# ScalarE issue order and DMA queue choice around the second layer's weight loading and folding, with the matching handles in the first-layer unit code

A Trainium2 kernel in Tile, reviewed for correctness before it was run.

## The reference

~~~python
import numpy as np
import jax
import jax.numpy as jnp
def _softmax(x, axis=-1):
    return jax.nn.softmax(x, axis=axis)
def _gelu(x):
    return jax.nn.gelu(x, approximate=True)
def _silu(x):
    return jax.nn.silu(x)
def _sigmoid(x):
    return jax.nn.sigmoid(x)
def _layernorm(x, axis=-1, eps=1e-05):
    m = jnp.mean(x, axis=axis, keepdims=True)
    v = jnp.var(x, axis=axis, keepdims=True)
    return (x - m) / jnp.sqrt(v + eps)
def _scatter_add(tgt, idx, src, axis=0):
    return tgt.at[idx].add(src)
def _segment_sum(src, seg, n):
    return jax.ops.segment_sum(src, seg, n)
kernel_name = 'mk_prb_d2_jaxref_r4_11d51d'
def setup_inputs(seed: int=0):
    np.random.seed(seed)
    _w = jnp.asarray
    def _L0_attn_setup():
        import jax, jax.numpy as jnp
        import numpy as np
        DIM_Q = 256
        DIM_K = 256
        DIM_V = 256
        OUT_DIM = 256
        B, N = (4, 512)
        def _layer_norm(h, gamma, beta, eps=1e-05):
            mu = jnp.mean(h, axis=-1, keepdims=True)
            var = jnp.mean(jnp.square(h - mu), axis=-1, keepdims=True)
            return (h - mu) * jax.lax.rsqrt(var + eps) * gamma + beta
        key = jax.random.key(seed)
        ks = jax.random.split(key, 8)
        s_in = 1.0 / np.sqrt(DIM_Q)
        s_v = 1.0 / np.sqrt(DIM_V)
        return {'x': jax.random.normal(ks[0], (B, N, DIM_Q), dtype=jnp.float32), 'Wq': jax.random.normal(ks[1], (DIM_Q, DIM_K), dtype=jnp.float32) * s_in, 'Wk': jax.random.normal(ks[2], (DIM_Q, DIM_K), dtype=jnp.float32) * s_in, 'Wv': jax.random.normal(ks[3], (DIM_Q, DIM_V), dtype=jnp.float32) * s_in, 'Wfc': jax.random.normal(ks[4], (DIM_V, OUT_DIM), dtype=jnp.float32) * s_v, 'bfc': jax.random.normal(ks[5], (OUT_DIM,), dtype=jnp.float32) * 0.02, 'gamma': jnp.ones((DIM_V,), dtype=jnp.float32), 'beta': jnp.zeros((DIM_V,), dtype=jnp.float32)}
    _L0_attn_in = _L0_attn_setup()
    def _L0_ffn_setup():
        import jax, jax.numpy as jnp
        import numpy as np
        HIDDEN = 256
        INTER = 1024
        key = jax.random.key(seed)
        k1, k2, k3, k4, k5 = jax.random.split(key, 5)
        hidden_states = jax.random.normal(k1, (4, 512, HIDDEN), dtype=jnp.float32)
        W1 = jax.random.normal(k2, (HIDDEN, INTER), dtype=jnp.float32) * (1.0 / np.sqrt(HIDDEN))
        b1 = jax.random.normal(k3, (INTER,), dtype=jnp.float32) * 0.02
        W2 = jax.random.normal(k4, (INTER, HIDDEN), dtype=jnp.float32) * (1.0 / np.sqrt(INTER))
        b2 = jax.random.normal(k5, (HIDDEN,), dtype=jnp.float32) * 0.02
        return {'hidden_states': hidden_states, 'W1': W1, 'b1': b1, 'W2': W2, 'b2': b2}
    _L0_ffn_in = _L0_ffn_setup()
    def _L1_attn_setup():
        import jax, jax.numpy as jnp
        import numpy as np
        GROUP = 64
        MAX_REL = 32
        def _silu(x):
            return x * jax.nn.sigmoid(x)
        def _ln(x, w, b, eps=1e-05):
            m = x.mean(-1, keepdims=True)
            v = ((x - m) ** 2).mean(-1, keepdims=True)
            return (x - m) / jnp.sqrt(v + eps) * w + b
        def _rope(x):
            n, d = (x.shape[-2], x.shape[-1])
            half = d // 2
            pos = jnp.arange(n, dtype=x.dtype)
            inv_freq = 10000.0 ** (-jnp.arange(half, dtype=x.dtype) / half)
            sinusoid = pos[:, None] * inv_freq[None, :]
            sin, cos = (jnp.sin(sinusoid), jnp.cos(sinusoid))
            x1, x2 = (x[..., :half], x[..., half:])
            return jnp.concatenate([x1 * cos - x2 * sin, x2 * cos + x1 * sin], axis=-1)
        key = jax.random.key(seed)
        ks = jax.random.split(key, 8)
        B, N, D, QK, H = (4, 1024, 256, 64, 512)
        s = 0.02
        return {'x': jax.random.normal(ks[0], (B, N, D), dtype=jnp.float32), 'ln1_w': jnp.ones((D,), jnp.float32), 'ln1_b': jnp.zeros((D,), jnp.float32), 'Wqk': jax.random.normal(ks[1], (QK, D), jnp.float32) * s, 'bqk': jnp.zeros((QK,), jnp.float32), 'Wv': jax.random.normal(ks[2], (H, D), jnp.float32) * s, 'bv': jnp.zeros((H,), jnp.float32), 'Wg': jax.random.normal(ks[3], (H, D), jnp.float32) * s, 'bg': jnp.zeros((H,), jnp.float32), 'Wo': jax.random.normal(ks[4], (D, H), jnp.float32) * s, 'bo': jnp.zeros((D,), jnp.float32), 'ln2_w': jnp.ones((D,), jnp.float32), 'ln2_b': jnp.zeros((D,), jnp.float32), 'gamma': jax.random.normal(ks[5], (4, QK), jnp.float32) * 0.02, 'beta': jnp.zeros((4, QK), jnp.float32), 'pos_emb': jax.random.normal(ks[6], (2 * MAX_REL + 1,), jnp.float32)}
    _L1_attn_in = _L1_attn_setup()
    def _L1_ffn_setup():
        import jax, jax.numpy as jnp
        import numpy as np
        DIM = 256
        HID = 512
        E = 8
        K = 2
        R = 16
        B_, S_ = (2, 256)
        def _lora_in(xf, W, b, A, B):
            base = jnp.einsum('td,ehd->teh', xf, W)
            low = jnp.einsum('ter,ehr->teh', jnp.einsum('td,erd->ter', xf, A), B)
            return base + low + b
        def _lora_out(g, W, b, A, B):
            base = jnp.einsum('teh,edh->ted', g, W)
            low = jnp.einsum('ter,edr->ted', jnp.einsum('teh,erh->ter', g, A), B)
            return base + low + b
        key = jax.random.key(seed)
        ks = jax.random.split(key, 14)
        n = lambda k, shape, scale: jax.random.normal(k, shape, jnp.float32) * scale
        inp = {'x': jax.random.normal(ks[0], (B_, S_, DIM), jnp.float32), 'Wg': n(ks[1], (E, DIM), DIM ** (-0.5)), 'W1': n(ks[2], (E, HID, DIM), DIM ** (-0.5)), 'b1': jnp.zeros((E, HID), jnp.float32), 'A1': n(ks[3], (E, R, DIM), DIM ** (-0.5)), 'B1': n(ks[4], (E, HID, R), 0.01), 'W2': n(ks[5], (E, DIM, HID), HID ** (-0.5)), 'b2': jnp.zeros((E, DIM), jnp.float32), 'A2': n(ks[6], (E, R, HID), HID ** (-0.5)), 'B2': n(ks[7], (E, DIM, R), 0.01), 'W3': n(ks[8], (E, HID, DIM), DIM ** (-0.5)), 'b3': jnp.zeros((E, HID), jnp.float32), 'A3': n(ks[9], (E, R, DIM), DIM ** (-0.5)), 'B3': n(ks[10], (E, HID, R), 0.01)}
        return inp
    _L1_ffn_in = _L1_ffn_setup()
    _d = {'L0_attn_x': _L0_attn_in['x'], 'L0_attn_Wq': _L0_attn_in['Wq'], 'L0_attn_Wk': _L0_attn_in['Wk'], 'L0_attn_Wv': _L0_attn_in['Wv'], 'L0_attn_Wfc': _L0_attn_in['Wfc'], 'L0_attn_bfc': _L0_attn_in['bfc'], 'L0_attn_gamma': _L0_attn_in['gamma'], 'L0_attn_beta': _L0_attn_in['beta'], 'L0_ffn_W1': _L0_ffn_in['W1'], 'L0_ffn_b1': _L0_ffn_in['b1'], 'L0_ffn_W2': _L0_ffn_in['W2'], 'L0_ffn_b2': _L0_ffn_in['b2'], 'L1_attn_ln1_w': _L1_attn_in['ln1_w'], 'L1_attn_ln1_b': _L1_attn_in['ln1_b'], 'L1_attn_Wqk': _L1_attn_in['Wqk'], 'L1_attn_bqk': _L1_attn_in['bqk'], 'L1_attn_Wv': _L1_attn_in['Wv'], 'L1_attn_bv': _L1_attn_in['bv'], 'L1_attn_Wg': _L1_attn_in['Wg'], 'L1_attn_bg': _L1_attn_in['bg'], 'L1_attn_Wo': _L1_attn_in['Wo'], 'L1_attn_bo': _L1_attn_in['bo'], 'L1_attn_ln2_w': _L1_attn_in['ln2_w'], 'L1_attn_ln2_b': _L1_attn_in['ln2_b'], 'L1_attn_gamma': _L1_attn_in['gamma'], 'L1_attn_beta': _L1_attn_in['beta'], 'L1_attn_pos_emb': _L1_attn_in['pos_emb'], 'L1_ffn_Wg': _L1_ffn_in['Wg'], 'L1_ffn_W1': _L1_ffn_in['W1'], 'L1_ffn_b1': _L1_ffn_in['b1'], 'L1_ffn_A1': _L1_ffn_in['A1'], 'L1_ffn_B1': _L1_ffn_in['B1'], 'L1_ffn_W2': _L1_ffn_in['W2'], 'L1_ffn_b2': _L1_ffn_in['b2'], 'L1_ffn_A2': _L1_ffn_in['A2'], 'L1_ffn_B2': _L1_ffn_in['B2'], 'L1_ffn_W3': _L1_ffn_in['W3'], 'L1_ffn_b3': _L1_ffn_in['b3'], 'L1_ffn_A3': _L1_ffn_in['A3'], 'L1_ffn_B3': _L1_ffn_in['B3']}
    _x0 = _d['L0_attn_x']
    _d['L0_attn_x'] = jax.random.normal(jax.random.fold_in(jax.random.key(seed), 1), (4, 1024, 256), dtype=_x0.dtype)
    del _x0
    return _d
def reference(L0_attn_x, L0_attn_Wq, L0_attn_Wk, L0_attn_Wv, L0_attn_Wfc, L0_attn_bfc, L0_attn_gamma, L0_attn_beta, L0_ffn_W1, L0_ffn_b1, L0_ffn_W2, L0_ffn_b2, L1_attn_ln1_w, L1_attn_ln1_b, L1_attn_Wqk, L1_attn_bqk, L1_attn_Wv, L1_attn_bv, L1_attn_Wg, L1_attn_bg, L1_attn_Wo, L1_attn_bo, L1_attn_ln2_w, L1_attn_ln2_b, L1_attn_gamma, L1_attn_beta, L1_attn_pos_emb, L1_ffn_Wg, L1_ffn_W1, L1_ffn_b1, L1_ffn_A1, L1_ffn_B1, L1_ffn_W2, L1_ffn_b2, L1_ffn_A2, L1_ffn_B2, L1_ffn_W3, L1_ffn_b3, L1_ffn_A3, L1_ffn_B3):
    def _L0_attn_ref(x, Wq, Wk, Wv, Wfc, bfc, gamma, beta):
        import jax, jax.numpy as jnp
        import numpy as np
        DIM_Q = 256
        DIM_K = 256
        DIM_V = 256
        OUT_DIM = 256
        B, N = (4, 512)
        def _layer_norm(h, gamma, beta, eps=1e-05):
            mu = jnp.mean(h, axis=-1, keepdims=True)
            var = jnp.mean(jnp.square(h - mu), axis=-1, keepdims=True)
            return (h - mu) * jax.lax.rsqrt(var + eps) * gamma + beta
        q = jnp.einsum('bnd,dk->bnk', x, Wq)
        k = jnp.einsum('bnd,dk->bnk', x, Wk)
        v = jnp.einsum('bnd,dv->bnv', x, Wv)
        scale = 1.0 / np.sqrt(DIM_K)
        scores = jnp.einsum('bnk,bmk->bnm', q, k) * scale
        n = x.shape[1]
        causal = jnp.tril(jnp.ones((n, n), dtype=bool))
        scores = jnp.where(causal, scores, -jnp.inf)
        att = jax.nn.softmax(scores, axis=-1)
        out = jnp.einsum('bnm,bmv->bnv', att, v)
        out = _layer_norm(out + v, gamma, beta)
        return jnp.einsum('bnv,vo->bno', out, Wfc) + bfc
    def _L0_ffn_ref(hidden_states, W1, b1, W2, b2):
        import jax, jax.numpy as jnp
        import numpy as np
        HIDDEN = 256
        INTER = 1024
        h = jax.nn.relu(jnp.einsum('bsh,hi->bsi', hidden_states, W1) + b1)
        return jnp.einsum('bsi,ih->bsh', h, W2) + b2
    def _L1_attn_ref(x, ln1_w, ln1_b, Wqk, bqk, Wv, bv, Wg, bg, Wo, bo, ln2_w, ln2_b, gamma, beta, pos_emb):
        import jax, jax.numpy as jnp
        import numpy as np
        GROUP = 64
        MAX_REL = 32
        def _silu(x):
            return x * jax.nn.sigmoid(x)
        def _ln(x, w, b, eps=1e-05):
            m = x.mean(-1, keepdims=True)
            v = ((x - m) ** 2).mean(-1, keepdims=True)
            return (x - m) / jnp.sqrt(v + eps) * w + b
        def _rope(x):
            n, d = (x.shape[-2], x.shape[-1])
            half = d // 2
            pos = jnp.arange(n, dtype=x.dtype)
            inv_freq = 10000.0 ** (-jnp.arange(half, dtype=x.dtype) / half)
            sinusoid = pos[:, None] * inv_freq[None, :]
            sin, cos = (jnp.sin(sinusoid), jnp.cos(sinusoid))
            x1, x2 = (x[..., :half], x[..., half:])
            return jnp.concatenate([x1 * cos - x2 * sin, x2 * cos + x1 * sin], axis=-1)
        b, n, d = x.shape
        G = GROUP
        x = _ln(x, ln1_w, ln1_b)
        qk = _silu(x @ Wqk.T + bqk)
        v = _silu(x @ Wv.T + bv)
        heads = qk[..., None, :] * gamma + beta
        quad_q, lin_q, quad_k, lin_k = (heads[..., i, :] for i in range(4))
        quad_q, lin_q, quad_k, lin_k = map(_rope, (quad_q, lin_q, quad_k, lin_k))
        g = n // G
        rs = lambda t: t.reshape(b, g, G, t.shape[-1])
        qq, lq, qkk, lk, vg = map(rs, (quad_q, lin_q, quad_k, lin_k, v))
        idx = jnp.arange(G)
        dist = jnp.clip(jnp.abs(idx[:, None] - idx[None, :]), 0, MAX_REL)
        bias = pos_emb[dist]
        quad_att = jnp.einsum('bgid,bgjd->bgij', qq, qkk) / G + bias
        attn = jax.nn.relu(quad_att) ** 2
        quad_out = jnp.einsum('bgij,bgje->bgie', attn, vg)
        lin_kv = jnp.einsum('bgnd,bgne->bde', lk, vg) / n
        lin_out = jnp.einsum('bgnd,bde->bgne', lq, lin_kv)
        qo = quad_out.reshape(b, n, -1)
        lo = lin_out.reshape(b, n, -1)
        gate = _silu(x @ Wg.T + bg)
        out = gate * (qo + lo)
        out = out @ Wo.T + bo
        return _ln(out, ln2_w, ln2_b)
    def _L1_ffn_ref(x, Wg, W1, b1, A1, B1, W2, b2, A2, B2, W3, b3, A3, B3):
        import jax, jax.numpy as jnp
        import numpy as np
        DIM = 256
        HID = 512
        E = 8
        K = 2
        R = 16
        B_, S_ = (2, 256)
        def _lora_in(xf, W, b, A, B):
            base = jnp.einsum('td,ehd->teh', xf, W)
            low = jnp.einsum('ter,ehr->teh', jnp.einsum('td,erd->ter', xf, A), B)
            return base + low + b
        def _lora_out(g, W, b, A, B):
            base = jnp.einsum('teh,edh->ted', g, W)
            low = jnp.einsum('ter,edr->ted', jnp.einsum('teh,erh->ter', g, A), B)
            return base + low + b
        orig_shape = x.shape
        xf = x.reshape(-1, x.shape[-1])
        scores = jax.nn.softmax(xf @ Wg.T, axis=-1)
        expert_weights, expert_indices = jax.lax.top_k(scores, K)
        expert_weights = expert_weights / expert_weights.sum(-1, keepdims=True)
        gates = (jax.nn.one_hot(expert_indices, E, dtype=xf.dtype) * expert_weights[..., None]).sum(axis=1)
        h1 = _lora_in(xf, W1, b1, A1, B1)
        h3 = _lora_in(xf, W3, b3, A3, B3)
        g = jax.nn.silu(h1) * h3
        y_e = _lora_out(g, W2, b2, A2, B2)
        y = jnp.einsum('te,ted->td', gates, y_e)
        return y.reshape(orig_shape)
    x = L0_attn_x
    xn = _layernorm(x, axis=-1)
    x = x + _L0_attn_ref(xn, L0_attn_Wq, L0_attn_Wk, L0_attn_Wv, L0_attn_Wfc, L0_attn_bfc, L0_attn_gamma, L0_attn_beta) + _L0_ffn_ref(xn, L0_ffn_W1, L0_ffn_b1, L0_ffn_W2, L0_ffn_b2)
    xn = _layernorm(x, axis=-1)
    x = x + _L1_attn_ref(xn, L1_attn_ln1_w, L1_attn_ln1_b, L1_attn_Wqk, L1_attn_bqk, L1_attn_Wv, L1_attn_bv, L1_attn_Wg, L1_attn_bg, L1_attn_Wo, L1_attn_bo, L1_attn_ln2_w, L1_attn_ln2_b, L1_attn_gamma, L1_attn_beta, L1_attn_pos_emb) + _L1_ffn_ref(xn, L1_ffn_Wg, L1_ffn_W1, L1_ffn_b1, L1_ffn_A1, L1_ffn_B1, L1_ffn_W2, L1_ffn_b2, L1_ffn_A2, L1_ffn_B2, L1_ffn_W3, L1_ffn_b3, L1_ffn_A3, L1_ffn_B3)
    return x
_drawn_inputs = setup_inputs
def setup_inputs(seed=0):
    import zlib
    import numpy as np
    out = dict(_drawn_inputs(seed))
    spreads = {'L0_attn_gamma': (1.0, 0.2),
     'L0_attn_beta': (0.0, 0.1),
     'L1_attn_ln1_w': (1.0, 0.2),
     'L1_attn_ln1_b': (0.0, 0.1),
     'L1_attn_bqk': (0.0, 2.0),
     'L1_attn_bv': (0.0, 0.1),
     'L1_attn_bg': (0.0, 0.1),
     'L1_attn_bo': (0.0, 0.8),
     'L1_attn_ln2_w': (1.0, 0.2),
     'L1_attn_ln2_b': (0.0, 0.275),
     'L1_attn_beta': (0.0, 2.0),
     'L1_ffn_b1': (0.0, 0.328),
     'L1_ffn_b2': (0.0, 0.368),
     'L1_ffn_b3': (0.0, 0.352)}
    factors = {'L0_ffn_b1': 3.359,
     'L1_attn_Wqk': 48.499,
     'L1_attn_gamma': 45.801,
     'L1_ffn_A1': 5.904,
     'L1_ffn_B1': 5.857,
     'L1_ffn_A2': 6.156,
     'L1_ffn_B2': 6.155,
     'L1_ffn_A3': 6.221,
     'L1_ffn_B3': 6.161,
     'L1_attn_pos_emb': 6.132}
    for name, (base, spread) in spreads.items():
        noise = np.random.default_rng([zlib.crc32(name.encode()), seed]).standard_normal(out[name].shape)
        drawn = base * np.exp(spread * noise) if base else spread * noise
        out[name] = jnp.asarray(drawn.astype(out[name].dtype))
    for name, factor in factors.items():
        out[name] = (out[name] * factor).astype(out[name].dtype)
    return out
~~~

## The kernel before

This version passed the check below.

Parts that the change does not touch are left out, as marked.

~~~python
from contextlib import ExitStack
import concourse.bass as bass
import concourse.tile as tile
from concourse import mybir
from concourse.bass import ts
from concourse.masks import make_identity
from concourse._compat import with_exitstack
F32 = mybir.dt.float32
AF = mybir.ActivationFunctionType
ALU = mybir.AluOpType
AX = mybir.AxisListType
I32 = mybir.dt.int32
PSUM = bass.MemoryType.PSUM
DRAM = bass.MemoryType.DRAM
P = 128
B, N, D = 4, 1024, 256
NT = N // P
DC = D // P
INTER = 1024
IC = INTER // P
QK, H1, G = 64, 512, 64
HC = H1 // P
E, HID, R = 8, 512, 16
EC = HID // P
EPS = 1e-5
FAR = -1e30
COLS, _n = {}, 0
for _name, _w in (("b1", IC), ("gamma", DC), ("beta", DC), ("ln1_w", DC), ("ln1_b", DC),
                  ("bg", HC), ("eb1", E * EC), ("eb3", E * EC)):
    COLS[_name] = (_n, _w)
    _n += _w
NCOLS = _n
ROWS, _n = {}, 0
for _name, _w in (("bfc", D), ("b2", D), ("bqk", QK), ("bv", H1), ("bo", D), ("ln2_w", D),
                  ("ln2_b", D), ("gamma", 4 * QK), ("beta", 4 * QK)):
    ROWS[_name] = (_n, _w)
    _n += _w
NROWS = _n
EWN = 2 * DC * HID + EC * D
EW1, EW3, EB1, EB3, W13 = 0, DC * HID, 2 * DC * HID, 2 * DC * HID + EC, 2 * DC * HID + 2 * EC
EB2, W2B = EC * D, EC * D + D
LN_ = D + HID
TB = 256
RS = B * N + TB
NPAIR = 2 * B * N
NBLK = NPAIR // TB + E - 1
NSURE = NPAIR // TB + E // 2
BT = B * NT
@with_exitstack
def block_kernel(ctx: ExitStack, tc: tile.TileContext, x, wq, wk, wv, wfc, w1, w2, wqk, wvl, wg,
                 wo, wr, ew, el, eb2, cols, rows, rope, posb, out):
    nc = tc.nc
    pers = ctx.enter_context(tc.tile_pool(name="pers", bufs=1))
    small = ctx.enter_context(tc.tile_pool(name="small", bufs=3))
    NP = NT // 2
    nc.scalar.add_instruction(mybir.InstLoadActFuncSet(name=nc.get_next_instruction_name(), act_func_set_id=6))
    xs = []
    for b in range(B):
        xb = pers.tile([P, NT, D], F32, name=f"x{b}")
        xs.append(xb)
    landed = mybir.DependencyInfo(mybir.DependencyClass.Sync, mybir.DependencyReason.DATA)
    def load_x(b, p, n=1, after=None):
        tt = slice(2 * p, 2 * (p + n))
        w = nc.sync.dma_start(out=xs[b][:, tt, :], in_=x[b].rearrange("(t p) d -> p t d", p=P)[:, tt, :])
        if after is not None:
            tc.add_manual_dep(w.ins, after.name, landed, reason="what is needed first goes first")
    def weight(pool, src, shape, name, eng=nc.sync):
        w = pool.tile(shape, F32, name=name)
        eng.dma_start(out=w, in_=src)
        return w
    colt = pers.tile([P, NCOLS], F32, name="colt")
    RE = ROWS["bqk"][0]
    rowt = pers.tile([P, NROWS - RE], F32, name="rowt")
    def col(name, i=0):
        n = COLS[name][0] + i
        return colt[:, n : n + 1]
# ... lines 77 to 79 left out
    ident = pers.tile([P, P], F32, name="ident")
    make_identity(nc, ident)
    epst = pers.tile([P, 1], F32, name="epst")
    nc.vector.memset(epst, EPS)
    causal = pers.tile([P, P], F32, name="causal")
# ... lines 85 to 87 left out
    revi = pers.tile([P, E], F32, name="revi")
    base = pers.tile([P, E], F32, name="base")
# ... lines 90 to 92 left out
    ones = pers.tile([P, P], F32, name="ones")
    nc.gpsimd.memset(ones, 1.0)
    upper = pers.tile([P, P], F32, name="upper")
# ... lines 96 to 98 left out
    blkn = pers.tile([P, NBLK], F32, name="blkn")
    nc.gpsimd.iota(blkn, pattern=[[1, NBLK]], base=0, channel_multiplier=0,
                   allow_small_or_imprecise_dtypes=True)
    step = pers.tile([P, B * N // TB], F32, name="step")
    nc.gpsimd.iota(step, pattern=[[TB, B * N // TB]], base=0, channel_multiplier=0,
                   allow_small_or_imprecise_dtypes=True)
    zero = pers.tile([P, D], F32, name="zero")
    nc.gpsimd.memset(zero, 0.0)
    fold = pers.tile([P, 2, QK], F32, name="fold")
    oh1 = pers.tile([P, BT, E], F32, name="oh1")
    oh2 = pers.tile([P, BT, E], F32, name="oh2")
    rank = pers.tile([P, BT, E], F32, name="rank")
    seen = pers.tile([P, BT + 1, E], F32, name="seen")
    nc.gpsimd.memset(seen[:, 0, :], 0.0)
    gate1 = pers.tile([P, BT], F32, name="gate1")
    gate2 = pers.tile([P, BT], F32, name="gate2")
    inv1 = pers.tile([P, BT], F32, name="inv1")
    qk = pers.tile([P, BT, QK], F32, name="qk")
    mean1 = pers.tile([P, BT, 2], F32, name="mean1")
    rstd12 = pers.tile([P, BT], F32, name="rstd12")
    put1 = pers.tile([P, BT], I32, name="put1")
    put2 = pers.tile([P, BT], I32, name="put2")
    slot1 = pers.tile([P, BT], I32, name="slot1")
    slot2 = pers.tile([P, BT], I32, name="slot2")
    etab = pers.tile([P, NBLK], I32, name="etab")
    rtab = pers.tile([P, NBLK], I32, name="rtab")
    ztab = pers.tile([P, E], I32, name="ztab")
    live = pers.tile([P, 1], I32, name="live")
    dram = ctx.enter_context(tc.tile_pool(name="dram", bufs=1, space=DRAM))
    wm13 = dram.tile([E, P, W13], F32, name="wm13")
    wm2 = dram.tile([E, P, W2B], F32, name="wm2")
    xg = dram.tile([E * RS, D], F32, name="xg")
    yg = dram.tile([NBLK * TB, D], F32, name="yg")
    xld = [dram.tile([P, DC, N], F32, name=f"xld{b}") for b in range(B)]
    def stats(src, mv, t, tag="st"):
        st = small.tile([P, 6], F32, tag=tag, name="st")
        w = nc.vector.bn_stats(st, src)
        nc.vector.bn_aggr(mv[:, t, :], st)
        return w.ins
    def rsqrt(dst, var, scale=1.0):
        nc.scalar.activation(dst, var, AF.Ln, bias=epst, scale=scale)
        nc.scalar.activation(dst, dst, AF.Exp, scale=-0.5)
    def rsqrt_by_steps(var, n):
        v = small.tile([P, n], F32, tag="nv", name="v")
        nc.vector.tensor_scalar(v, var, EPS, None, ALU.add)
        i = small.tile([P, n], I32, tag="ni", name="i")
        nc.vector.tensor_scalar(i, v.bitcast(I32), 1, None, ALU.logical_shift_right)
        y = small.tile([P, n], F32, tag="ny", name="y")
        nc.vector.tensor_scalar(y.bitcast(I32), i, -1.0, float(0x5F3759DF), ALU.mult, ALU.add)
        d = small.tile([P, n], F32, tag="nd", name="d")
# ... lines 149 to 153 left out
    def rstd_of(var, tag, n=NT):
        rstd = small.tile([P, n], F32, tag=tag, name="rstd")
        rsqrt(rstd, var)
        return rstd
    def normalise(dst, src, mv, rstd, t):
        nc.vector.tensor_scalar(dst, src, mv[:, t, 0:1], rstd[:, t : t + 1], ALU.subtract, ALU.mult)
    sent = []
    def sends(w):
        tc.declare_no_dep(w.ins, group="sent", reason="rows differ")
        tc.add_to_no_dep_group("sent", w.ins)
        sent.append(w.ins)
    l1w = ctx.enter_context(tc.tile_pool(name="l1w", bufs=1))
    wqr_s = l1w.tile([P, DC, QK + E], F32, name="wqr_s")
    wvl_s = l1w.tile([P, DC, H1], F32, name="wvl_s")
    wg_s = l1w.tile([P, DC, H1], F32, name="wg_s")
    wo_s = l1w.tile([P, HC, D], F32, name="wo_s")
    rope_s = l1w.tile([P, NT, QK], F32, name="rope_s")
    posb_s = l1w.tile([P, P], F32, name="posb_s")
    bg_s = l1w.tile([P, HC], F32, name="bg_s")
    hg_s = l1w.tile([P, 2, 4, QK], F32, name="hg_s")
    hb_s = l1w.tile([P, 2, 4, QK], F32, name="hb_s")
    xl0 = l1w.tile([P, DC, N], F32, name="xl0")
    with ExitStack() as l0:
        wp = l0.enter_context(tc.tile_pool(name="l0w", bufs=1))
        p_sc = l0.enter_context(tc.tile_pool(name="p_sc", bufs=2, space=PSUM))
        p_mm = l0.enter_context(tc.tile_pool(name="p_mm", bufs=4, space=PSUM))
        qk_s = wp.tile([P, DC, D], F32, name="qk_s")
        vo_s = wp.tile([P, DC, 2, D], F32, name="vo_s")
        bias0 = wp.tile([P, D], F32, name="bias0")
        def bank(shape, name):
            return p_mm.tile(shape, F32, tag="mm", name=name)
        act = l0.enter_context(tc.tile_pool(name="l0a", bufs=2))
        w1_s = wp.tile([P, DC, INTER], F32, name="w1_s")
        w2_s = wp.tile([P, IC, D], F32, name="w2_s")
        wa = act.tile([P, 3, DC, D], F32, tag="wt", name="wa")
        wb = act.tile([P, 3, DC, D], F32, tag="wt", name="wb")
        wq_s, wk_s, wv_s = wa[:, 0], wa[:, 1], wa[:, 2]
        wfc_s, wqT, wkT = wb[:, 0], wb[:, 1], wb[:, 2]
        wvT = act.tile([P, DC, D], F32, tag="lt", name="wvT", bufs=1)
        early = act.tile([P, 3 * D], F32, tag="att", name="early", bufs=3)
        nc.scalar.dma_start(out=wq_s, in_=wq)
        load_x(0, 0)
        nc.sync.dma_start(out=wk_s, in_=wk)
        load_x(0, 1)
        nc.sync.dma_start(out=colt, in_=cols)
        def held(after, out, in_):
            w = nc.sync.dma_start(out=out, in_=in_)
            tc.add_manual_dep(w.ins, after.name, landed, reason="what is needed first goes first")
        def loads(after):
# ... lines 203 to 209 left out
        def turned(src):
            pt = bank([P, DC, D], "pt")
            for c in range(DC):
                for k in range(DC):
                    nc.tensor.transpose(pt[:, k, ts(c, P)], src[:, c, ts(k, P)], ident)
            return pt
        def product(aT, w):
            pm = bank([P, DC, D], "pm")
# ... lines 218 to 222 left out
        def fuse_scores():
            loads(first.stats)
            fuse_scores.q = nc.vector.tensor_scalar(wqT, turned(wq_s), D ** -0.5, None, ALU.mult).ins
            fuse_scores.k = nc.scalar.copy(wkT, turned(wk_s)).ins
            fuse_scores.qk = nc.vector.tensor_copy(qk_s, product(wqT, wkT)).ins
        def fuse_values():
            vm = small.tile([P, DC], F32, tag="vm", name="vm", bufs=1)
            with tc.issue_after(fuse_scores.qk):
                nc.vector.tensor_reduce(vm, wv_s, AX.X, ALU.add)
            nc.vector.tensor_scalar(vm, vm, 1.0 / D, None, ALU.mult)
            nc.vector.tensor_tensor(vo_s[:, :, 0, :], wv_s, vm.unsqueeze(2).to_broadcast([P, DC, D]), ALU.subtract)
            pt = turned(vo_s[:, :, 0, :])
            for k in range(DC):
                fuse_values.last = nc.scalar.mul(wvT[:, k, :], pt[:, k, :], col("gamma", k)).ins
            nc.vector.tensor_copy(vo_s[:, :, 1, :], product(wvT, wfc_s))
            bb = early[:, 2 * D :].rearrange("p (k n) -> p k n", k=DC)
            for k in range(DC):
                nc.gpsimd.tensor_copy(bb[:, k, :], col("beta", k).to_broadcast([P, P]))
            pm = bank([P, D], "pm")
            for k in range(DC):
# ... lines 243 to 245 left out
        def second(after):
            def load(eng, **k):
                tc.add_manual_dep(eng.dma_start(**k).ins, after.name, landed, reason="what is needed first goes first")
            load_x(1, 0, NP, after)
            raw = act.tile([P, DC, QK], F32, tag="sq", name="raw", bufs=1)
            load(nc.sync, out=raw, in_=wqk)
            load(nc.sync, out=wqr_s[:, :, QK:], in_=wr)
            load(nc.sync, out=rowt, in_=rows[RE:].partition_broadcast(P))
            load(nc.sync, out=wvl_s, in_=wvl)
            load(nc.sync, out=wg_s, in_=wg)
            load(nc.sync, out=wo_s, in_=wo)
            load(nc.sync, out=rope_s, in_=rope)
            load(nc.scalar, out=yg[NSURE * TB :, :].rearrange("(k p) d -> p k d", p=P),
                 in_=zero.unsqueeze(1).to_broadcast([P, (NBLK - NSURE) * TB // P, D]))
            nc.gpsimd.memset(posb_s, FAR)
            for g in range(P // G):
                load(nc.sync, out=posb_s[ts(g, G), ts(g, G)], in_=posb)
            for name, at in (("eb1", EB1), ("eb3", EB3)):
                nb = COLS[name][0]
                load(nc.sync, out=wm13[:, :, at : at + EC].rearrange("e p m -> p e m"),
                     in_=cols[:, nb : nb + E * EC].rearrange("p (e m) -> p e m", e=E))
            for e in range(E):
                load(nc.sync, out=wm2[e, :, EB2:], in_=eb2[e].partition_broadcast(P))
            return raw
        def fold_second(raw):
            bb = act.tile([P, DC, P], F32, tag="zT", name="bb")
            for c in range(DC):
                nc.gpsimd.tensor_copy(bb[:, c, :], col("ln1_b", c).to_broadcast([P, P]))
            for w, name, n in ((raw, "bqk", QK), (wvl_s, "bv", H1)):
                pm = bank([P, n], "pm")
# ... lines 276 to 279 left out
            for m in range(HC):
                for c in range(DC):
                    nc.tensor.matmul(pm[:, m : m + 1], wg_s[:, c, ts(m, P)], col("ln1_b", c),
                                     start=(c == 0), stop=(c == DC - 1))
            n = COLS["bg"][0]
            nc.vector.tensor_tensor(bg_s, pm, colt[:, n : n + HC], ALU.add)
            with tc.issue_after(fuse_values.last):
                for c in range(DC):
                    nc.scalar.mul(wqr_s[:, c, 0:QK], raw[:, c, :], col("ln1_w", c))
                    nc.scalar.mul(wvl_s[:, c, :], wvl_s[:, c, :], col("ln1_w", c))
                    nc.scalar.mul(wg_s[:, c, :], wg_s[:, c, :], col("ln1_w", c))
            for dst, name in ((hg_s, "gamma"), (hb_s, "beta")):
                src = row(name).rearrange("p (i d) -> p i d", i=4)
                nc.gpsimd.tensor_copy(dst[:, 1], src)
# ... lines 294 to 298 left out
        def merge(u, after):
            e, c = u // DC, u % DC
            if c == 0:
                lt = act.tile([96, LN_], F32, tag="lt", name="lt", bufs=1)
                for k in range(3):
                    w = nc.sync.dma_start(out=lt[32 * k : 32 * k + R, :], in_=el[e][:, k * LN_ : (k + 1) * LN_])
                    tc.add_manual_dep(w.ins, after.name, landed, reason="what is needed first goes first")
                merge.lt = lt
            lt = merge.lt
            wt = act.tile([P, 3, HID], F32, tag="wt", name="wt")
            w = nc.sync.dma_start(out=wt, in_=ew[e].rearrange("p (k c w) -> p k c w", k=3, c=DC)[:, :, c, :])
            tc.add_manual_dep(w.ins, after.name, landed, reason="what is needed first goes first")
            f1, f3, f2 = lt[0:R, :], lt[32 : 32 + R, :], lt[64 : 64 + R, :]
            def multiply():
                pab, pc = (p_sc.tile([P, 2, HID], F32, tag="sc", name=n) for n in ("pab", "pc"))
# ... lines 314 to 319 left out
                for k, p in enumerate((pa, pb, pc.rearrange("p i d -> p (i d)"))):
                    nc.vector.tensor_tensor(wt[:, k, :], p, wt[:, k, :], ALU.add)
                nc.sync.dma_start(
                    out=wm13[e, :, 0:EB1].rearrange("p (k c w) -> p k c w", k=2, c=DC)[:, :, c, :], in_=wt[:, 0:2, :])
                nc.sync.dma_start(out=wm2[e, :, ts(c, HID)], in_=wt[:, 2, :])
            return multiply
        xns, xnTs = {}, {}
        def first(u):
            b, p = divmod(u, NP)
            xb = xs[b]
            mv = small.tile([P, 2, 2], F32, tag="mv0", name="mv")
# ... lines 331 to 333 left out
            xn = xns[u] = act.tile([P, 2, D], F32, tag="xn", name="xn", bufs=7)
            for i in range(2):
                normalise(xn[:, i, :], xb[:, 2 * p + i, :], mv, rstd, i)
        def first_turn(u):
            pt = bank([P, DC, 2 * P], "pt")
            for i in range(2):
                for c in range(DC):
                    nc.tensor.transpose(pt[:, c, ts(i, P)], xns[u][:, i, ts(c, P)], ident)
            xnT = xnTs[u] = act.tile([P, DC, 2 * P], F32, tag="xnT", name="xnT", bufs=6)
            first_turn.copy = nc.scalar.copy(xnT, pt).ins
        def add_bias(u):
            b, p = divmod(u, NP)
# ... lines 346 to 348 left out
        def queries(u):
# ... lines 350 to 354 left out
            qT = act.tile([P, DC, 2 * P], F32, tag="qT", name="qT")
            qTs[u] = nc.scalar.copy(qT, pm).ins
            return qT
        def scores(u, qT):
            b, p = divmod(u, NP)
            atts = []
            for i in range(2):
                t = 2 * p + i
                n = (t + 1) * P
                sc = p_sc.tile([P, N], F32, tag="sc", name="sc")
# ... lines 365 to 370 left out
                nmax = small.tile([P, 1], F32, tag="nmax", name="nmax")
                nc.vector.tensor_reduce(nmax, sc[:, :n], AX.X, ALU.max, negate=True)
                att = act.tile([P, N], F32, tag="att", name="att", bufs=3)
                rsum = small.tile([P, 1], F32, tag="rsum", name="rsum")
                nc.scalar.activation(att[:, :n], sc[:, :n], AF.Exp, bias=nmax, accum_out=rsum)
                rinv = small.tile([P, 1], F32, tag="rinv", name="rinv")
                nc.vector.reciprocal(rinv, rsum)
# ... lines 378 to 380 left out
        def hidden(u, hT, ms):
            for m2 in ms:
# ... lines 383 to 387 left out
                for j in range(2):
                    nc.scalar.activation(hT[:, 2 * m2 + j, :], pm[:, j, :], AF.Relu, bias=col("b1", 2 * m2 + j))
        def turns(u, i, atts, attT):
            t = 2 * (u % NP) + i
            for j0 in range(0, t + 1, 4):
                js = min(4, t + 1 - j0)
                pt = bank([P, 4, P], "pt")
                for j in range(js):
                    nc.tensor.transpose(pt[:, j, :], atts[i][:, ts(j0 + j, P)], ident)
                copy = nc.vector.tensor_copy if i else nc.scalar.copy
                copy(attT[:, j0 : j0 + js, ts(i, P)], pt[:, 0:js, :])
        def weighted(u, attT):
            b, p = divmod(u, NP)
            pz = bank([P, DC, 2 * P], "pz")
            last = 2 * p + 1
            for c in range(DC):
                for j in range(last + 1):
                    q0 = P if j == last else 0
                    nc.tensor.matmul(pz[:, c, q0:], xns[b * NP + j // 2][:, j % 2, ts(c, P)],
                                     attT[:, j, q0:], start=(j == 0), stop=(j == last))
            zT = act.tile([P, DC, 2 * P], F32, tag="zT", name="zT")
            nc.vector.tensor_tensor(zT, pz, xnTs[u], ALU.add)
            return zT
        xrs = {}
        def finish(u, hT, zT):
            b, p = divmod(u, NP)
            po = bank([P, 2, D], "po")
            for i in range(2):
                n = b * NT + 2 * p + i
                xt = xs[b][:, 2 * p + i, :]
                for m in range(IC):
                    nc.tensor.matmul(po[:, i, :], hT[:, m, ts(i, P)], w2_s[:, m, :],
                                     start=(m == 0), stop=(m == IC - 1))
                pv = bank([P, 2, D], "pv")
                for c in range(DC):
                    nc.tensor.matmul(pv, zT[:, c, ts(i, P)], vo_s[:, c, :, :],
                                     start=(c == 0), stop=(c == DC - 1))
                nc.vector.tensor_tensor(xt, po[:, i, :], xt, ALU.add)
                sq = act.tile([P, D], F32, tag="sq", name="sq", bufs=1)
                var = small.tile([P, 1], F32, tag="var", name="var")
                nc.scalar.activation(sq, pv[:, 0, :], AF.Square, accum_out=var)
                rs = small.tile([P, 1], F32, tag="rs", name="rs")
                rsqrt(rs, var, 1.0 / D)
                nc.vector.scalar_tensor_tensor(xt, pv[:, 1, :], rs, xt, ALU.mult, ALU.add)
                stats(xt, mean1, n)
        def norms(u):
            b, p = divmod(u, NP)
            n = b * NT + 2 * p
            var = mean1[:, n : n + 2, 1]
            rs = rstd_of(var, "rstd1", 2)
            var2 = small.tile([P, 2], F32, tag="var2", name="var2")
            nc.vector.tensor_tensor(var2, var, rs, ALU.mult)
            nc.vector.tensor_tensor(var2, var2, rs, ALU.mult)
            rs2 = rstd_of(var2, "rstd2", 2)
            nc.vector.tensor_tensor(rs, rs, rs2, ALU.mult)
            nc.vector.scalar_tensor_tensor(inv1[:, n : n + 2], var2, EPS, rs2, ALU.add, ALU.mult)
            xl = act.tile([P, 2, D], F32, tag="xl", name="xl", bufs=1)
# ... lines 445 to 447 left out
            xr = xrs[u] = act.tile([P, 2, D], F32, tag="xr", name="xr", bufs=5)
            for i in range(2):
                nc.scalar.mul(xr[:, i, :], xl[:, i, :], inv1[:, n + i : n + i + 1])
            both = xs[b][:, 2 * p : 2 * p + 2, :]
            nc.gpsimd.tensor_tensor(both, both, row("ln2_b").unsqueeze(1).to_broadcast([P, 2, D]), ALU.add)
            return xl
        def norms_turn(u, xl):
            b, p = divmod(u, NP)
            pt = bank([P, DC, 2 * P], "pt")
            for i in range(2):
                for c in range(DC):
                    nc.tensor.transpose(pt[:, c, ts(i, P)], xl[:, i, ts(c, P)], ident)
            if b == 0:
                xlT = xl0[:, :, ts(p, 2 * P)]
            else:
                xlT = act.tile([P, DC, 2 * P], F32, tag="xlT", name="xlT")
            nc.scalar.copy(xlT, pt)
            if b:
                nc.sync.dma_start(out=xld[b][:, :, ts(p, 2 * P)], in_=xlT)
            return xlT
        def logits(u, xlT, lg):
# ... lines 469 to 478 left out
        def route(b, lg):
            bt = ts(b, NT)
            every = [P, NT, E]
            def largest(lg, oh):
                m = small.tile([P, NT], F32, tag="m", name="m", bufs=4)
# ... lines 484 to 486 left out
                top = small.tile([P, NT], F32, tag="top", name="top")
# ... lines 488 to 491 left out
            lg2 = small.tile(every, F32, tag="lg2", name="lg2", bufs=2)
            nc.vector.scalar_tensor_tensor(lg2, oh1[:, bt, :], FAR, lg, ALU.mult, ALU.add)
            m2 = largest(lg2, oh2[:, bt, :])
            gb = small.tile([P, NT], F32, tag="gb", name="gb")
            nc.vector.tensor_tensor(gb, m2, m1, ALU.subtract)
            nc.vector.tensor_tensor(gb, gb, inv1[:, bt], ALU.mult)
            route.exp = nc.scalar.activation(gb, gb, AF.Exp).ins
            both = small.tile(every, F32, tag="both", name="both", bufs=2)
            nc.vector.tensor_tensor(both, oh1[:, bt, :], oh2[:, bt, :], ALU.add)
# ... lines 501 to 504 left out
        def send(b, both, gb):
# ... lines 506 to 511 left out
            where = small.tile(every, F32, tag="where", name="where", bufs=2)
            nc.vector.tensor_tensor(where, rank[:, bt, :], base.unsqueeze(1).to_broadcast(every), ALU.add)
            for oh, put in ((oh1, put1), (oh2, put2)):
                at = small.tile(every, F32, tag="at", name="at", bufs=2)
                nc.vector.tensor_tensor(at, oh[:, bt, :], where, ALU.mult)
                fs = small.tile([P, NT], F32, tag="fs", name="fs")
                nc.vector.tensor_reduce(fs, at, AX.X, ALU.add)
                nc.vector.tensor_copy(put[:, bt], fs)
            ga = small.tile([P, NT], F32, tag="ga", name="ga")
# ... lines 521 to 529 left out
        U = B * NP
        first(0)
        fuse_scores()
        first_turn(0)
        with tc.issue_after(fuse_scores.qk), tc.issue_after(first_turn.copy):
            first(1)
        qT = queries(0)
# ... lines 537 to 539 left out
        for u in range(U):
            b, p = divmod(u, NP)
            if p == 0:
                lg = small.tile([P, NT, E], F32, tag="lg", name="lg", bufs=2)
# ... lines 544 to 549 left out
            hT = act.tile([P, IC, 2 * P], F32, tag="hT", name="hT", bufs=1)
            if u == 0:
                hidden(u, hT, range(IC // 4))
            attT = act.tile([P, NT, 2 * P], F32, tag="attT", name="attT", bufs=1)
# ... lines 554 to 561 left out
            if u == 0:
                fuse_values()
            multiply = merge(u, qTs[u])
            if u + 1 < U:
# ... lines 566 to 580 left out
            if u + 1 == U:
                multiply()
            finish(u, hT, zT)
            if u + 1 < U:
                multiply()
# ... lines 586 to 593 left out
    p_a = ctx.enter_context(tc.tile_pool(name="p_a", bufs=2, space=PSUM))
    p_b = ctx.enter_context(tc.tile_pool(name="p_b", bufs=2, space=PSUM))
    p_c = ctx.enter_context(tc.tile_pool(name="p_c", bufs=2, space=PSUM))
    p_d = ctx.enter_context(tc.tile_pool(name="p_d", bufs=2, space=PSUM))
    with ExitStack() as l1:
        def table():
            pn = p_a.tile([P, E], F32, tag="a", name="pn")
            nc.tensor.matmul(pn, ones, seen[:, BT, :], start=True, stop=True)
            count = small.tile([P, E], F32, tag="count", name="count", bufs=1)
            nc.vector.tensor_copy(count, pn)
            tail = small.tile([P, E], F32, tag="tail", name="tail", bufs=1)
            nc.vector.tensor_tensor(tail, count, base, ALU.add)
            nc.vector.tensor_copy(ztab, tail)
            for e in range(E):
                r = nc.sync.value_load(ztab[0:1, e : e + 1], min_val=e * RS, max_val=e * RS + B * N)
                sends(nc.sync.dma_start(out=xg[bass.ds(r, TB), :].rearrange("(k p) d -> p k d", p=P), in_=zero.unsqueeze(1).to_broadcast([P, TB // P, D])))
            ns = B * N // TB
            more = tb.tile([P, E, ns], F32, tag="more", name="more")
            nc.vector.tensor_tensor(more, count.unsqueeze(2).to_broadcast([P, E, ns]),
                                    step.unsqueeze(1).to_broadcast([P, E, ns]), ALU.is_gt)
            nblk = small.tile([P, E], F32, tag="nblk", name="nblk", bufs=1)
            nc.vector.tensor_reduce(nblk, more, AX.X, ALU.add)
            upto = small.tile([P, E + 1], F32, tag="upto", name="upto", bufs=1)
# ... lines 617 to 621 left out
            past = tb.tile(by, F32, tag="past", name="past")
            nc.vector.tensor_tensor(past, blkn.unsqueeze(2).to_broadcast(by),
                                    upto[:, 1 : E + 1].unsqueeze(1).to_broadcast(by), ALU.is_ge)
            eblk = small.tile([P, NBLK], F32, tag="eblk", name="eblk", bufs=1)
# ... lines 626 to 630 left out
            rblk = small.tile([P, NBLK], F32, tag="rblk", name="rblk", bufs=1)
            nc.vector.tensor_reduce(rblk, past[:, :, 0 : E - 1], AX.X, ALU.add)
            nc.vector.tensor_tensor(rblk, blkn, rblk, ALU.subtract)
            nc.vector.tensor_scalar(eblk, eblk, float(RS), None, ALU.mult)
            nc.vector.scalar_tensor_tensor(rblk, rblk, float(TB), eblk, ALU.mult, ALU.add)
            nc.vector.tensor_scalar(rblk, rblk, tail[:, E - 1 : E], None, ALU.min)
            nc.vector.tensor_copy(rtab, rblk)
            start = small.tile([P, E], F32, tag="start", name="start", bufs=1)
            nc.vector.tensor_scalar(start, upto[:, 0:E], float(TB), None, ALU.mult)
            where = tb.tile([P, BT, E], F32, tag="wheres", name="where")
            nc.vector.tensor_tensor(where, rank, start.unsqueeze(1).to_broadcast([P, BT, E]), ALU.add)
            for oh, slot in ((oh1, slot1), (oh2, slot2)):
                at = tb.tile([P, BT, E], F32, tag="ats", name="at")
                nc.vector.tensor_tensor(at, oh, where, ALU.mult)
                fs = small.tile([P, BT], F32, tag="fsl", name="fs", bufs=1)
                nc.vector.tensor_reduce(fs, at, AX.X, ALU.add)
                nc.vector.tensor_copy(slot, fs)
        def fetch(i):
            e = nc.sync.value_load(etab[0:1, i : i + 1], min_val=0, max_val=E - 1)
            r = nc.gpsimd.value_load(rtab[0:1, i : i + 1], min_val=0, max_val=(E - 1) * RS + B * N)
            xt = exp.tile([P, TB // P, D], F32, tag="xt", name="xt")
            got = nc.gpsimd.dma_start(out=xt, in_=xg[bass.ds(r, TB), :].rearrange("(k p) d -> p k d", p=P))
            for w in sent:
                tc.add_manual_dep(got.ins, w.name, landed, reason="every row is in its slot")
            w13 = expw.tile([P, W13], F32, tag="w13", name="w13")
            nc.sync.dma_start(out=w13, in_=wm13[bass.ds(e, 1), :, :].rearrange("o p k -> p (o k)"))
            w2 = expw.tile([P, W2B], F32, tag="w2", name="w2")
            nc.sync.dma_start(out=w2, in_=wm2[bass.ds(e, 1), :, :].rearrange("o p k -> p (o k)"))
            return xt, w13, w2
        def turn(xt):
            px = p_a.tile([P, DC, TB], F32, tag="a", name="px")
            for k in range(TB // P):
                for c in range(DC):
                    nc.tensor.transpose(px[:, c, ts(k, P)], xt[:, k, ts(c, P)], ident)
            xT = exp.tile([P, DC, TB], F32, tag="xT", name="xT")
            nc.scalar.copy(xT, px)
            return xT
        def up(xT, w13):
            g = exp.tile([P, EC, TB], F32, tag="g", name="g")
            for m2 in range(EC // 2):
                p1 = p_b.tile([P, 2, TB], F32, tag="b", name="p1")
                p3 = p_c.tile([P, 2, TB], F32, tag="c", name="p3")
# ... lines 673 to 678 left out
                s = exp.tile([P, 2, TB], F32, tag="s", name="s")
# ... lines 680 to 687 left out
        def down(i, w2, g):
            yt = exp.tile([P, TB // P, D], F32, tag="yt", name="yt")
            py = p_d.tile([P, TB // P, D], F32, tag="d", name="py")
            for k in range(TB // P):
                for m in range(EC):
                    nc.tensor.matmul(py[:, k, :], g[:, m, ts(k, P)], w2[:, m * D : (m + 1) * D],
                                     start=(m == 0), stop=(m == EC - 1))
            nc.vector.tensor_tensor(yt, py, w2[:, EB2:W2B].unsqueeze(1).to_broadcast([P, TB // P, D]), ALU.add)
            nc.scalar.dma_start(out=yg[ts(i, TB), :].rearrange("(k p) d -> p k d", p=P), in_=yt)
        def blocks(i0, i1):
            last = None
            xt, w13, w2 = fetch(i0)
            xT = turn(xt)
            for i in range(i0, i1):
# ... lines 702 to 704 left out
                if i + 1 < i1:
                    xT = turn(nxt[0])
                if last is not None:
                    down(*last)
                last = (i, w2, g)
                _, w13, w2 = nxt
            down(*last)
        def experts():
            more = nc.values_load(live[0:1, 0:1], min_val=0, max_val=NBLK)
            blocks(0, NSURE)
            with tc.If(more > NSURE):
                blocks(NSURE, NBLK)
        ys = {}
        def gather(b, pace):
            y = ys[b] = gat.tile([P, NT, 2, D], F32, tag="y", name="y", bufs=2)
            for t in range(NT):
                n = b * NT + t
                for k, slot in enumerate((slot1, slot2)):
                    w = nc.gpsimd.indirect_dma_start(
                        out=y[:, t, k, :], out_offset=None, in_=yg,
                        in_offset=bass.IndirectOffsetOnAxis(ap=slot[:, n : n + 1], axis=0))
                    if k == 0:
                        tc.add_manual_dep(w.ins, pace[t].name, landed, reason="leave room for other transfers")
# ... lines 728 to 733 left out
        def store(b, t, n):
            nc.sync.dma_start(out=out[b].rearrange("(t p) d -> p t d", p=P)[:, t : t + n, :], in_=xs[b][:, t : t + n, :])
        T = 4
        HQ = QK // 2
        NH = NT // T
# ... lines 739 to 742 left out
        def tokens(b):
# ... lines 744 to 746 left out
            else:
                a.xl = mid.tile([P, DC, N], F32, tag="xl1", name="xl1")
            if b:
                nc.sync.dma_start(out=a.xl, in_=xld[b])
        def heads(b):
            a = at[b]
            bt = ts(b, NT)
            with tc.issue_after(route.exp):
                nc.scalar.activation(qk[:, bt, :], qk[:, bt, :], AF.Silu)
            a.r = mid.tile([P, NT, 4, QK], F32, tag="r", name="r")
            for h in range(NH):
# ... lines 758 to 760 left out
                hd = tmp.tile(shape, F32, tag="hd", name="hd")
# ... lines 762 to 768 left out
                u = tmp.tile(half, F32, tag="u", name="u")
                w = tmp.tile(half, F32, tag="u", name="w")
# ... lines 771 to 777 left out
        def values(b):
            a = at[b]
            a.pace1, a.pace2 = [], []
            a.v = big.tile([P, NT, H1], F32, tag="v", name="v")
            for t in range(NT):
                pv = p_a.tile([P, H1], F32, tag="a", name="pv")
                for c in range(DC):
                    nc.tensor.matmul(pv, a.xl[:, c, ts(t, P)], wvl_s[:, c, :],
                                     start=(c == 0), stop=(c == DC - 1))
                w = nc.vector.tensor_tensor(a.v[:, t, :], pv, row("bv"), ALU.add)
                if t % 2 == 0:
                    a.pace1.append(w.ins)
                with tc.issue_after(route.exp):
                    nc.scalar.activation(a.v[:, t, :], a.v[:, t, :], AF.Silu)
        def groups(b):
            a = at[b]
            qlT = a.qlT = mid.tile([P, N], F32, tag="qlT", name="qlT")
            kkT = mid.tile([P, T * P], F32, tag="kkT", name="kkT")
            a.attnT = mid.tile([P, NT, P], F32, tag="attnT", name="attnT")
            rf = a.r.rearrange("p t i d -> p t (i d)")
            for h in range(NH):
                quad = low if h else high
                pq = p_b.tile([P, T, P], F32, tag="b", name="pq")
                pk = p_c.tile([P, T, P], F32, tag="c", name="pk")
                for t in range(T):
                    nc.tensor.transpose(pq[:, t, :], rf[:, h * T + t, 0:P], ident)
                    nc.tensor.transpose(pk[:, t, :], rf[:, h * T + t, P : 2 * P], ident)
                a.pace1.append(nc.vector.tensor_copy(qlT[:, ts(h, T * P)], pq.rearrange("p t n -> p (t n)")).ins)
                nc.scalar.copy(kkT[quad, :], pk[quad].rearrange("p t n -> p (t n)"))
            plk = p_d.tile([P, H1], F32, tag="d", name="plk")
# ... lines 808 to 813 left out
            pss = [p_b.tile([P, T, P], F32, tag="b", name="ps"), p_c.tile([P, T, P], F32, tag="c", name="ps")]
# ... lines 815 to 819 left out
            plks = mid.tile([P, H1], F32, tag="plks", name="plks")
            nc.scalar.copy(plks, plk)
            for h in range(NH):
                tt = slice(h * T, (h + 1) * T)
                sim = mid.tile([P, T, P], F32, tag="sim", name="sim", bufs=2)
                nc.vector.scalar_tensor_tensor(sim, pss[h], 1.0 / G, posb_s.unsqueeze(1).to_broadcast([P, T, P]),
                                               ALU.mult, ALU.add)
                a.ready = nc.vector.scalar_tensor_tensor(a.attnT[:, tt, :], sim, 0.0, sim, ALU.max, ALU.mult).ins
                a.pace1.append(a.ready)
            pf = p_d.tile([P, H1], F32, tag="d", name="pf")
            nc.tensor.matmul(pf, fold.rearrange("p k d -> p (k d)"), plks, start=True, stop=True)
            a.linkv = mid.tile([P, H1], F32, tag="linkv", name="linkv")
            nc.scalar.copy(a.linkv, pf)
        def gates(b):
            a = at[b]
            a.gd = late.tile([P, HC, N], F32, tag="gd", name="gd")
# ... lines 836 to 842 left out
        def gate_sum(a, m, h):
            pg = p_b.tile([P, T * P], F32, tag="b", name="pg")
# ... lines 845 to 848 left out
        def gated(b):
            a = at[b]
            if b:
                a.gd = late.tile([P, HC, N], F32, tag="gd", name="gd")
            for m in range(HC):
                gates, pos = [], []
                for h in range(NH):
                    if b:
                        pg = gate_sum(a, m, h)
                        gate = mid.tile([P, T * P], F32, tag="gate", name="gate", bufs=3)
# ... lines 859 to 862 left out
                    pos.append(p_c.tile([P, T * P], F32, tag="c", name="po"))
# ... lines 864 to 873 left out
        def project(b):
# ... lines 875 to 880 left out
            for n0, nn in ((0, 4), (4, 2), (6, 1), (7, 1)) if end else ((0, T), (T, T)):
                o = late.tile([P, T, D], F32, tag="o", name="o", bufs=2)
                mvo = small.tile([P, T, 2], F32, tag="mvo", name="mvo")
                for t in range(nn):
                    n = n0 + t
                    pj = p_d.tile([P, D], F32, tag="d", name="pj")
# ... lines 887 to 891 left out
                if end:
                    rstdo = small.tile([P, T], F32, tag="rstdo", name="rstdo", bufs=2)
# ... lines 894 to 905 left out
        def pool(stack, name):
            return stack.enter_context(tc.tile_pool(name=name, bufs=1, reuse_waits="tile"))
        with ExitStack() as ex:
            expw = ex.enter_context(tc.tile_pool(name="expw", bufs=2, reuse_waits="tile"))
# ... lines 910 to 920 left out
            exp = ex.enter_context(tc.tile_pool(name="exp", bufs=2, reuse_waits="tile"))
# ... lines 922 to 999 left out
def kernel(**inputs):
# ... lines 1001 to 1004 left out
    for name, a in _layout(inputs).items():
        arrays[f"in_{name}_dram"] = a
        args.append(nc.dram_tensor(f"in_{name}_dram", a.shape, mybir.dt.from_np(a.dtype),
                                   kind="ExternalInput").ap())
    args.append(nc.dram_tensor("out_0_dram", (B, N, D), F32, kind="ExternalOutput").ap())
# ... lines 1010 to 1014 left out
~~~

## The change

The change keeps ScalarE free for the first unit of layer 0. The scaling of the second layer's weights by `ln1_w` is queued behind the Square activation in `finish` instead of behind the gamma scaling in `fuse_values`. The zero fill of the tail of `yg` moves from the ScalarE DMA queue to the sync queue, so that its wait no longer stands in front of activations. The arithmetic is unchanged.

~~~diff
--- before.py
+++ after.py
@@ -232,9 +232,9 @@
             nc.vector.tensor_scalar(vm, vm, 1.0 / D, None, ALU.mult)
             nc.vector.tensor_tensor(vo_s[:, :, 0, :], wv_s, vm.unsqueeze(2).to_broadcast([P, DC, D]), ALU.subtract)
             pt = turned(vo_s[:, :, 0, :])
             for k in range(DC):
-                fuse_values.last = nc.scalar.mul(wvT[:, k, :], pt[:, k, :], col("gamma", k)).ins
+                nc.scalar.mul(wvT[:, k, :], pt[:, k, :], col("gamma", k))
             nc.vector.tensor_copy(vo_s[:, :, 1, :], product(wvT, wfc_s))
             bb = early[:, 2 * D :].rearrange("p (k n) -> p k n", k=DC)
             for k in range(DC):
                 nc.gpsimd.tensor_copy(bb[:, k, :], col("beta", k).to_broadcast([P, P]))
@@ -254,9 +254,9 @@
             load(nc.sync, out=wvl_s, in_=wvl)
             load(nc.sync, out=wg_s, in_=wg)
             load(nc.sync, out=wo_s, in_=wo)
             load(nc.sync, out=rope_s, in_=rope)
-            load(nc.scalar, out=yg[NSURE * TB :, :].rearrange("(k p) d -> p k d", p=P),
+            load(nc.sync, out=yg[NSURE * TB :, :].rearrange("(k p) d -> p k d", p=P),
                  in_=zero.unsqueeze(1).to_broadcast([P, (NBLK - NSURE) * TB // P, D]))
             nc.gpsimd.memset(posb_s, FAR)
             for g in range(P // G):
                 load(nc.sync, out=posb_s[ts(g, G), ts(g, G)], in_=posb)
@@ -282,9 +282,9 @@
                     nc.tensor.matmul(pm[:, m : m + 1], wg_s[:, c, ts(m, P)], col("ln1_b", c),
                                      start=(c == 0), stop=(c == DC - 1))
             n = COLS["bg"][0]
             nc.vector.tensor_tensor(bg_s, pm, colt[:, n : n + HC], ALU.add)
-            with tc.issue_after(fuse_values.last):
+            with tc.issue_after(finish.sq):
                 for c in range(DC):
                     nc.scalar.mul(wqr_s[:, c, 0:QK], raw[:, c, :], col("ln1_w", c))
                     nc.scalar.mul(wvl_s[:, c, :], wvl_s[:, c, :], col("ln1_w", c))
                     nc.scalar.mul(wg_s[:, c, :], wg_s[:, c, :], col("ln1_w", c))
@@ -424,9 +424,9 @@
                                      start=(c == 0), stop=(c == DC - 1))
                 nc.vector.tensor_tensor(xt, po[:, i, :], xt, ALU.add)
                 sq = act.tile([P, D], F32, tag="sq", name="sq", bufs=1)
                 var = small.tile([P, 1], F32, tag="var", name="var")
-                nc.scalar.activation(sq, pv[:, 0, :], AF.Square, accum_out=var)
+                finish.sq = nc.scalar.activation(sq, pv[:, 0, :], AF.Square, accum_out=var).ins
                 rs = small.tile([P, 1], F32, tag="rs", name="rs")
                 rsqrt(rs, var, 1.0 / D)
                 nc.vector.scalar_tensor_tensor(xt, pv[:, 1, :], rs, xt, ALU.mult, ALU.add)
                 stats(xt, mean1, n)
~~~

## The check

The check is the build for the chip, then a run in the instruction-level simulator with its race detector on. The run must end, and the outputs must be finite and agree with the reference within bounds. The ways it can end:

A. it passes
B. a data race: two accesses to the same memory (SBUF, PSUM or DRAM) that nothing orders, a PSUM bank conflict among them
C. a semaphore race: a wait that different increments can meet, or an increment or clear that is not ordered with a wait and can change what the wait sees
D. deadlock or hang: instructions wait on each other for ever, whether the build finds the cycle, the simulator stops, or the run times out
E. NaN or inf turns up in an output or on the way
F. wrong values: finite, but they differ from the reference by more than the check allows
G. a read of memory that was never written or still holds another tile's data, or an access out of bounds
H. the build refuses the kernel: no space, an operand or instruction that the hardware rules do not allow, or a check of the builder such as low-precision accumulation
I. the chip stops the program with an error

## The review, before the run

The change alters no arithmetic, shape or dtype. What can break is ordering, slots and whether `finish.sq` exists when it is used.

**1. The new edge against the `sq` slot (least trusted).**
- `second` allocates `raw = act.tile([P, DC, QK], F32, tag="sq", name="raw", bufs=1)`. `finish` allocates `sq = act.tile([P, D], F32, tag="sq", name="sq", bufs=1)`. Both share one physical slot.
- `raw` is freed only after its last readers. Among them are the two `nc.scalar.mul(wqr_s[:, c, 0:QK], raw[:, c, :], ...)` in `fold_second`.
- Those multiplies now sit under `tc.issue_after(finish.sq)`. They cannot be issued before the last Square traced so far, which is i=1 of the latest `finish`.

The call sites of `second` and `fold_second` are not shown, so three orders have to be weighed.

- (a) `second`, `finish(0)`, `fold_second`. The tag is first written in the order raw, sq(0,0), sq(0,1). sq(0,0) waits for raw to be released, raw waits for the multiplies, and the multiplies wait for sq(0,1), which comes after sq(0,0). This is a closed cycle. The old edge to `fuse_values.last` allowed this order: that instruction needs no `sq` slot, so the scheduler could lift the raw multiplies ahead of the Square. The matmul that reads `raw` could take the fourth `mm` bank beside po, pv(0) and pv(1).
- (b) `finish(0)`, `second`, `fold_second`, `finish(1)`. The order is sq(0,1), raw, sq(1,0). The edge points backwards and is harmless.
- (c) Both calls before `finish(0)`. `finish.sq` does not exist yet, and tracing stops with an attribute error.

Evidence for placing `second` early:
- It loads `rowt`, which `norms` reads through `row("ln2_b")`. It also loads the weights behind `wqr_s`, which the first logits should need.
- Its loads are held behind an `after` instruction so that they follow earlier loads, which suits a prefetch.
- The old edge could only matter if `raw` was in its slot before `finish(0)`. In order (b), raw's load already waits for sq(0,1). sq(0,1) depends on `vo_s`, and through `wvT` on `fuse_values.last`.

Evidence for `fold_second` after `finish(0)`: the author refers to `finish.sq`, so a `finish` should already have been traced. The lines left out after `finish(u, hT, zT)` have room for it, before the logits that need the folded weights. Together these favour order (a).

**2. Other multiplies under the edge.** `wvl_s` and `wg_s` are scaled in place, after the matmuls that read the unscaled values. They use no `sq` slot, so delaying them only delays their consumers. Safe.

**3. `fuse_values.last` removed.** The only visible reader was the replaced line. A hidden reader would raise an attribute error, but the edit looks consistent.

**4. `yg` fill on the sync queue.** NBLK is 39 and NSURE is 36, so the fill covers 768 rows of 1 KiB, far below the per-engine descriptor limit in the Trainium skill's "DMA: Bandwidth & Descriptors". It has the same `after` dependency and the same source `zero`, set by an early memset. `yg` is a tracked DRAM tile, so the later writes by `down` and the gathers stay ordered. Safe.

**5. Races and semaphores.** The new edge only adds order within ScalarE. Readers of `wqr_s`, `wvl_s` and `wg_s` still follow their writers by data dependency, and no semaphore is written by hand. Safe.

**6. PSUM.** No bank, shape or start flag changes. `pv` is still read by the Square and by the `scalar_tensor_tensor`. If the Square cannot get its slot, pv stays held, which is part of the same stall.

**7. Numerics and uninitialised reads.** Operands are identical and in the same data order. A finite wrong value or a NaN has no source here.

The verdict rests on whether `raw` comes before the `sq` tiles of `finish(0)` in the order in which the tag is first written. The design of the loads says that it does. The scheduler would then find no instruction able to free the slot and report a deadlock during the build.

Chances: A 30%, B 1%, C 1%, D 54%, E 1%, F 1%, G 1%, H 10%, I 1%.

Forecast: D

## The result

The version deadlocked.

~~~text
DeadlockException: Deadlock detected!
Tile xn_1307 (needed by I-1308, InstTensorScalarPtr from kernel.py::159) is waiting for a slot of tag 'xn' (without tag= or offset=, a tile's tag is its name) of pool 'l0a' (bufs=7); all of that tag's slots are held by xn_1112, xn_188, xn_233, xn_284, xn_437, xn_678, xn_899.
Tile sq_454 (needed by I-456, InstActivation from kernel.py::428) is waiting for a slot of tag 'sq' (without tag= or offset=, a tile's tag is its name) of pool 'l0a' (bufs=1); all of that tag's slots are held by raw_289.
If the tiles on a line above must be live at the same time, raise bufs= for their tag or give some of them another tag.
  line 1010, in kernel: with tile.TileContext(nc) as tc:
~~~

## The repair

A later version passed the same check. Against the failing version:

~~~diff
--- before.py
+++ after.py
@@ -241,19 +241,19 @@
             pm = bank([P, D], "pm")
             for k in range(DC):
                 nc.tensor.matmul(pm, bb[:, k, :], wfc_s[:, k, :], start=(k == 0), stop=(k == DC - 1))
             nc.vector.tensor_tensor(bias0, pm, early[:, 0:D], ALU.add)
             nc.vector.tensor_tensor(bias0, bias0, early[:, D : 2 * D], ALU.add)
         def second(after):
             def load(eng, **k):
                 tc.add_manual_dep(eng.dma_start(**k).ins, after.name, landed, reason="what is needed first goes first")
             load_x(1, 0, NP, after)
-            raw = act.tile([P, DC, QK], F32, tag="sq", name="raw", bufs=1)
+            raw = wp.tile([P, DC, QK], F32, name="raw")
             load(nc.sync, out=raw, in_=wqk)
             load(nc.sync, out=wqr_s[:, :, QK:], in_=wr)
             load(nc.sync, out=rowt, in_=rows[RE:].partition_broadcast(P))
             load(nc.sync, out=wvl_s, in_=wvl)
             load(nc.sync, out=wg_s, in_=wg)
             load(nc.sync, out=wo_s, in_=wo)
             load(nc.sync, out=rope_s, in_=rope)
             load(nc.sync, out=yg[NSURE * TB :, :].rearrange("(k p) d -> p k d", p=P),
                  in_=zero.unsqueeze(1).to_broadcast([P, (NBLK - NSURE) * TB // P, D]))
~~~

## Why

**The fault.** Two lines claim the single slot of tag `sq` in pool `l0a`: `raw = act.tile([P, DC, QK], F32, tag="sq", name="raw", bufs=1)` in `second`, and `sq = act.tile([P, D], F32, tag="sq", name="sq", bufs=1)` in `finish`. The change adds an order that contradicts this sharing. It puts the three lines of `ln1_w` multiplies of `fold_second` under `tc.issue_after(finish.sq)`. One of them, `nc.scalar.mul(wqr_s[:, c, 0:QK], raw[:, c, :], col("ln1_w", c))`, reads `raw`.

**Code order.** The tool names `raw_289` as holder and `sq_454` as waiter. Taking the numbers to rise as the code is traced, `raw` comes first. The Square at `kernel.py::428`, which needs `sq_454`, comes next. The multiplies come last: they name `finish.sq`, so a `finish` had already been traced, and a cycle needs that Square to come after `raw` in the tag's order.

**The cycle.**
- The Square that needs `sq_454` waits for `raw_289` to give up the only slot.
- `raw_289` is released only after its last readers, the multiplies among them.
- The multiplies may not be issued before `finish.sq`. That instruction is a Square that takes `sq_454` or a later tile of the same tag, and so cannot go before `sq_454` has its slot.

**Why the old version built.** Its edge went to `fuse_values.last`, which needs no `sq` slot. The multiplies were traced after the Square, but the scheduler may reorder ready work. It could issue them ahead of the Square and so free the slot.

**The other line of the message.** `xn_1307` finds all seven `xn` slots held. `weighted` reads the `xn` tiles of its batch up to its own unit, so an early one stays live until `weighted` has run for the batch's later units. This line is a consequence: the repair touches no `xn` line and leaves `bufs=7`, and the run passes. The path by which the stuck Square stopped the `xn` readers is not settled.

**The repair.** `raw = wp.tile([P, DC, QK], F32, name="raw")` gives `raw` a slot and tag of its own in `l0w`. The Square no longer waits for `raw`. The edge to `finish.sq` stays, but the Square's slot no longer depends on the multiplies, so this cycle is gone rather than hidden. The cost is 2 × 64 × 4 = 512 bytes per partition; the passing build shows that it fits.

**What has no part in it.** The `yg` fill on `nc.sync`, the dropped `fuse_values.last`, and the edge over the `wvl_s` and `wg_s` multiplies all remain in the repaired version, which passes.

**Not settled.** The call sites of `second` and `fold_second` are among the lines left out. Their order is inferred from the message and the cycle. Which trip of `finish` owns `sq_454`, and which Square `finish.sq` named, are not shown. Either leaves the cycle as described. Taking only the `raw` multiply out of the `issue_after` block should also break it (not run).

## On a chip

The build stopped with the exception, so no program reached a chip and no harm on one is shown. The code asks for an order that cannot be met with one slot, so this is a real contradiction and not an objection of the checker alone. This rests on the code and the tool message.

## The review in hindsight

The review was right. The deciding step was to notice that "Both share one physical slot" and to join it to the new edge, giving order (a): "sq(0,0) waits for raw to be released, raw waits for the multiplies, and the multiplies wait for sq(0,1)". The tool named the same waiter and holder, `sq` and `raw`.

With the call sites left out, it listed three possible orders. It chose the one that fits the tool message, from visible code: `second` loads `rowt`, which `norms` reads, and `finish.sq` can only be named after a `finish` has been traced. It also explained why the old edge had passed, which kept the earlier passing build from counting as evidence. It did not foresee the secondary `xn` line, which does not bear on the cause. No real flaw shows in the deciding step.

## What to carry to other kernels

When a manual issue-order edge is added or moved, list the slots that the later instructions must free and the slots that the target instruction needs. If a tile that the held instructions read shares a one-slot tag with a tile that the target writes, and is first written before it, the edge closes a cycle. A version that passed may have relied on the scheduler moving the later reader ahead of the waiter. Giving the long-lived tile its own slot keeps the wanted order and breaks that cycle, at the cost of the extra space.
